# A change to a kernel

A Trainium2 kernel in Tile for eight cores. Each change is traced through the code before it is run; then its result is given, and at the end why.

## The inputs

From the reference program:

~~~python
kernel_name = 'mk_prb_d1_jaxref_r8_76b629'
~~~

The reference program's inputs, by name, type and shape, before any split over the cores:

~~~text
L0_attn_x: bfloat16 [16, 256, 128]
L0_attn_Wq: bfloat16 [128, 128]
L0_attn_bq: bfloat16 [128]
L0_attn_Wk: bfloat16 [128, 128]
L0_attn_bk: bfloat16 [128]
L0_attn_Wv: bfloat16 [128, 128]
L0_attn_bv: bfloat16 [128]
L0_attn_Wo: bfloat16 [128, 128]
L0_attn_bo: bfloat16 [128]
L0_attn_rel_emb: bfloat16 [32, 16]
L0_ffn_router_weight: bfloat16 [8, 128]
L0_ffn_router_bias: bfloat16 [8]
L0_ffn_gate_up_proj: bfloat16 [8, 512, 128]
L0_ffn_gate_up_proj_bias: bfloat16 [8, 512]
L0_ffn_down_proj: bfloat16 [8, 128, 256]
L0_ffn_down_proj_bias: bfloat16 [8, 128]
~~~

## The kernel

This version passes the check below.

~~~python
import math
from contextlib import ExitStack
import ml_dtypes
import numpy as np
import concourse.bass as bass
from concourse import mybir
from concourse.dve_ops import TENSOR_ADD_SAT
from concourse.libnrt import (
    TRN2_NUM_CORES_PER_NODE,
    PhysicalAddress,
    get_dma_mask_from_physical,
    logical_to_physical_core_id,
)
ACT = mybir.ActivationFunctionType
ALU = mybir.AluOpType
AX = mybir.AxisListType
F32 = mybir.dt.float32
BF = mybir.dt.bfloat16
H, HD, D, N, T = 16, 8, 128, 256, 512
E, I = 8, 256
SCALE = HD ** -0.5
ALPHA, LIMIT = 1.702, 7.0
SILU_CAP = ALPHA * LIMIT / (1.0 + math.exp(-ALPHA * LIMIT))
NEG = -1e30
EPS = 1e-5
LIFT = 75.0
NCORES = 8
NODE = TRN2_NUM_CORES_PER_NODE
def input_shard_spec():
    return {"L0_attn_x": (("core_a", "core_b", "hbm"), None, None)}
def _one_hot():
    n = np.arange(N)
    large = 16 + (
        np.log(np.maximum(n, 1).astype(np.float32) / 16) / math.log(128 / 16) * 16
    ).astype(np.int32)
    bucket = np.where(n < 16, n, np.minimum(large, 31))
    table = np.zeros((32, 384), np.float32)
    table[bucket, n + 127] = 1.0
    return table.astype(ml_dtypes.bfloat16)
def _constants():
    c = np.zeros((128, 524), np.float32)
    c[:, 0:128] = np.eye(128)
    c[:, 128:256] = np.eye(128)[:, ::-1]
    for r in range(128):
        h = r // 8
        c[r, 256 + 128 * (h // 8) + 64 + h % 8] = -1.0
    for r in range(64):
        c[r, 512 + r // 8] = 1.0
    for i in range(8):
        c[64 + i, 512 + i] = 1.0
        c[64 + i, 522:524] = 1.0
    return c.astype(ml_dtypes.bfloat16)
def _arms(arm):
    rank = arm.logical % NCORES
    base = arm.logical - rank
    phys = [
        logical_to_physical_core_id(base + r, arm.node_id_4, trn_type="TRN2")
        for r in range(NCORES)
    ]
    masks = [0] + [get_dma_mask_from_physical(phys[r], phys[0]) for r in range(1, NCORES)]
    return rank, phys, masks
def kernel(tc, ins, outs):
    nc = tc.nc
    pe, act, dve, pool = (
        mybir.EngineType.PE, mybir.EngineType.Activation, mybir.EngineType.DVE, mybir.EngineType.Pool,
    )
    x = ins["L0_attn_x"]
    xf = x[:, :, :].flatten_outer_dims()
    out = outs[0]
    gu = ins["L0_ffn_gate_up_proj"][:, :, :].flatten_outer_dims()
    dn = ins["L0_ffn_down_proj"][:, :, :].flatten_outer_dims()
    const_d = nc.inline_tensor(_constants(), name="constants")
    onehot_d = nc.inline_tensor(_one_hot(), name="rel_onehot")
    tz = nc.dram_tensor("rel_rows", [H, 384], BF)
    cd = nc.dram_tensor("combine_rows", [E, T], BF)
    def row(ap):
        return ap[:].rearrange("(o d) -> o d", o=1)
    with (
        tc.sbuf_pool(name="sb", bufs=1) as sb,
        tc.sbuf_pool(name="work", bufs=3) as wk,
        tc.psum_pool(name="psF", bufs=2) as psF,
        tc.psum_pool(name="psO", bufs=1) as psO,
        tc.psum_pool(name="psY", bufs=1) as psY,
        ExitStack() as late,
        tc.manual_schedule(engines={pe, act, dve, pool}),
    ):
        st = sb.tile([64, 128], BF, name="st")
        nc.vector.memset(st[:], 0.0)
        eps = sb.tile([128, 1], F32, name="eps")
        nc.vector.memset(eps[:], EPS)
        xt = sb.tile([128, 4, 128], BF, name="xt")
        nc.sync.dma_start(out=xt[:], in_=xf.rearrange("(p t) d -> p t d", t=4))
        con = sb.tile([128, 524], BF, name="con")
        nc.scalar.dma_start(out=con[:], in_=const_d[:, :])
        rel = sb.tile([32, H], BF, name="rel")
        nc.gpsimd.dma_start(out=rel[:], in_=ins["L0_attn_rel_emb"][:, :])
        oneh = sb.tile([32, 384], BF, name="oneh")
        nc.gpsimd.dma_start(out=oneh[:], in_=onehot_d[:, :])
        wst = sb.tile([128, 4, 128], BF, name="wst")
        nc.sync.dma_start(out=wst[:, 0, :], in_=ins["L0_attn_Wq"][:, :])
        nc.sync.dma_start(out=wst[:, 1, :], in_=ins["L0_attn_Wk"][:, :])
        nc.sync.dma_start(out=st[41:42, :], in_=row(ins["L0_attn_bq"]))
        nc.sync.dma_start(out=st[42:43, :], in_=row(ins["L0_attn_bk"]))
        warm = sb.tile([128, 1], F32, name="warm")
        nc.scalar.activation(warm[:], eps[:], ACT.Sqrt)
        nc.scalar.dma_start(out=wst[:, 2, :], in_=ins["L0_attn_Wv"][:, :])
        nc.gpsimd.dma_start(
            out=st[0:32, :],
            in_=ins["L0_ffn_gate_up_proj_bias"][:, :].rearrange("e (t p) -> (e t) p", p=128),
        )
        nc.gpsimd.dma_start(out=st[32:40, :], in_=ins["L0_ffn_router_weight"][:, :])
        nc.gpsimd.dma_start(out=st[40:41, :], in_=row(ins["L0_attn_bv"]))
        rb = sb.tile([128, E], BF, name="rb")
        nc.gpsimd.dma_start(out=rb[:], in_=row(ins["L0_ffn_router_bias"]).broadcast_to([128, E]))
        nc.scalar.dma_start(out=wst[:, 3, :], in_=ins["L0_attn_Wo"][:, :])
        db = sb.tile([E, 128], BF, name="db")
        nc.sync.dma_start(out=db[:], in_=ins["L0_ffn_down_proj_bias"][:, :])
        bo = sb.tile([1, 128], BF, name="bo")
        nc.sync.dma_start(out=bo[:], in_=row(ins["L0_attn_bo"]))
        guT = sb.tile([128, E * 2 * I], BF, name="guT")
        for i in range(4):
            nc.sync.dma_start_transpose(
                out=guT[:, i * 1024:(i + 1) * 1024], in_=gu[i * 1024:(i + 1) * 1024, :]
            )
        ident, flip = con[:, 0:128], con[:, 128:256]
        ones = sb.tile([1, 128], BF, name="ones")
        nc.vector.memset(ones[:], 1.0)
        zero = sb.tile([128, 1], BF, name="zero")
        nc.vector.memset(zero[:], 0.0)
        wp = sb.tile([128, 2, 2, 128], BF, name="wp")
        nc.vector.memset(wp[:], 0.0)
        va = sb.tile([128, 4, H, HD + 1], BF, name="va")
        nc.vector.memset(va[:, :, :, HD], 1.0)
        tsb = sb.tile([H, 384], BF, name="tsb")
        nc.vector.memset(tsb[:, 0:127], NEG)
        qT = sb.tile([128, 2, T], BF, name="qT")
        nc.vector.memset(qT[64:128], 0.0)
        stats = sb.tile([128, 4, 6], F32, name="stats")
        mv = sb.tile([128, 4, 2], F32, name="mv")
        for t in range(4):
            nc.vector.bn_stats(stats[:, t, :], xt[:, t, :])
        for t in range(4):
            nc.vector.bn_aggr(mv[:, t, :], stats[:, t, :])
        rstd = sb.tile([128, 4], F32, name="rstd")
        nc.scalar.activation(rstd[:], mv[:, :, 1], ACT.Sqrt, bias=eps[:])
        pt = psF.tile([H, 384], F32, name="pt", tag="F")
        nc.tensor.matmul(pt[:], lhsT=rel[:], rhs=oneh[:], start=True, stop=True)
        tmx = sb.tile([H, 2], F32, name="tmx")
        nc.vector.tensor_reduce(tmx[:, 0:1], pt[:, 127:383], axis=AX.X, op=ALU.max)
        nc.vector.tensor_scalar(tmx[:, 1:2], tmx[:, 0:1], -SCALE, None, op0=ALU.mult)
        nc.scalar.activation(tsb[:, 127:384], pt[:, 127:384], ACT.Identity, bias=tmx[:, 1:2], scale=SCALE)
        nc.scalar.activation(warm[:], eps[:], ACT.Exp)
        nc.gpsimd.dma_start(out=tz[:, :], in_=tsb[:])
        bt = sb.tile([128, H, 256], BF, name="bt")
        for h0, h1 in ((0, 2), (2, 8), (8, 16)):
            src = bass.AP(tensor=tz, offset=384 * h0, ap=[[1, 128], [384, h1 - h0], [1, 256]])
            nc.gpsimd.dma_start(out=bt[:, h0:h1, :], in_=src)
        nc.vector.reciprocal(rstd[:], rstd[:])
        xn = sb.tile([128, 4, 128], BF, name="xn")
        for t in range(4):
            nc.vector.tensor_scalar(
                xn[:, t, :], xt[:, t, :], mv[:, t, 0:1], rstd[:, t:t + 1], op0=ALU.subtract, op1=ALU.mult
            )
        wT = sb.tile([128, 4, 128], BF, name="wT")
        early = ExitStack()
        psP = early.enter_context(tc.psum_pool(name="psP", bufs=1))
        pw = psP.tile([128, 4, 128], BF, name="pw")
        pst = psO.tile([128, 2, 64], BF, name="pst", tag="O")
        for w in range(2):
            nc.tensor.transpose(pw[:, w, :], wst[:, w, :], ident)
        nc.vector.tensor_copy(wT[:, 0:2, :], pw[:, 0:2, :])
        nc.vector.tensor_copy(wp[:, :, :, 0:64], pw[:, 0:2, :].rearrange("p w (a c) -> p w a c", a=2))
        xnT = sb.tile([128, T], BF, name="xnT")
        px = psF.tile([128, T], BF, name="px", tag="F")
        for t in range(4):
            nc.tensor.transpose(px[:, t * 128:(t + 1) * 128], xn[:, t, :], ident)
        def tokens(b):
            nc.vector.tensor_copy(
                xnT[:, b * N:(b + 1) * N].rearrange("d (p t) -> d t p", t=4),
                px[:].rearrange("d (t p) -> d t p", t=4)[:, :, 64 * b:64 * b + 64],
            )
        tokens(0)
        nc.tensor.transpose(pst[:, 0, :], st[:], con[0:64, 0:64])
        nc.tensor.transpose(pst[0:64, 1, :], st[:, 64:128], con[0:64, 0:64])
        cols = sb.tile([128, 43], F32, name="cols")
        nc.vector.tensor_copy(cols[:], pst[:, 0, 0:43])
        mask = sb.tile([128, 12], F32, name="mask")
        nc.vector.tensor_copy(mask[:], con[:, 512:524])
        nc.vector.tensor_copy(mask[0:64, 8:12:2], pst[0:64, 0, 41:43])
        nc.vector.tensor_copy(mask[0:64, 9:12:2], pst[0:64, 1, 41:43])
        colb = sb.tile([128, 9], BF, name="colb")
        nc.vector.tensor_copy(colb[:], pst[:, 0, 32:41])
        tokens(1)
        qk = sb.tile([128, 2, T], BF, name="qk")
        kT = sb.tile([128, 2, T], BF, name="kT")
        km = sb.tile([128, 8, 2, T], BF, name="km")
        half = [slice(0, N), slice(N, T)]
        def packed(b):
            pqk = psF.tile([128, 2, N], F32, name="pqk", tag="F")
            for w in (1, 0):
                nc.tensor.matmul(pqk[:, w, :], lhsT=wT[:, w, :], rhs=xnT[:, half[b]], start=True, stop=True)
            for w in (1, 0):
                nc.scalar.activation(qk[:, w, half[b]], pqk[:, w, :], ACT.Identity, bias=cols[:, 41 + w:42 + w])
        def project(w, a, dst):
            nc.tensor.matmul(dst, lhsT=wp[:, w, a, :], rhs=xnT[:], start=True, stop=True)
        def project_out(w, a, src):
            r = 64 + 64 * w
            nc.scalar.activation(
                (qT, kT)[w][0:r, a, :], src[0:r], ACT.Identity, bias=mask[0:r, 8 + 2 * w + a:9 + 2 * w + a]
            )
        packed(0)
        pk0 = psP.tile([128, 512], F32, name="pk0")
        pq0 = psP.tile([128, 512], F32, name="pq0")
        project(1, 0, pk0[:])
        project(0, 0, pq0[:])
        project_out(1, 0, pk0[:])
        project_out(0, 0, pq0[:])
        for w in range(2, 4):
            nc.tensor.transpose(pw[:, w, :], wst[:, w, :], ident)
        pr = psF.tile([128, 4, E], F32, name="pr", tag="F")
        for t in range(4):
            nc.tensor.matmul(pr[:, t, :], lhsT=xnT[:, t * 128:(t + 1) * 128], rhs=colb[:, 0:8], start=True, stop=True)
        lg = sb.tile([128, 4, E], F32, name="lg")
        top = sb.tile([128, 4, 8], F32, name="top")
        sel = sb.tile([128, 4, E], F32, name="sel")
        le = sb.tile([128, 4, E], F32, name="le")
        ee = sb.tile([128, 4, E], F32, name="ee")
        es = sb.tile([128, 4], F32, name="es")
        cmb = sb.tile([128, 4, E], BF, name="cmb")
        kx = sb.tile([128, 2, T], BF, name="kx")
        pk = sb.tile([128, 2, T], BF, name="pk")
        top1 = sb.tile([128, T], BF, name="top1")
        def scan(j, b):
            op, init = ((ALU.max, NEG), (ALU.min, -NEG))[j]
            nc.vector.tensor_tensor_scan(
                kx[:, j, half[b]], zero[:].broadcast_to([128, N]), qk[:, 1, half[b]], init, op0=ALU.add, op1=op
            )
        def ends(b):
            c = half[b]
            nc.vector.tensor_tensor(pk[:, :, c], kx[:, :, c], qk[:, 0:1, c].broadcast_to([128, 2, N]), op=ALU.mult)
        def larger(b):
            c = half[b]
            nc.vector.tensor_tensor(top1[:, c], pk[:, 0, c], pk[:, 1, c], op=ALU.max)
        shifts = {}
        def shift_in(b, tiles):
            psh = psF.tile([128, 2, N], F32, name="psh", tag="F")
            for a in tiles:
                nc.tensor.matmul(
                    psh[:, a, :], lhsT=con[:, 256 + 128 * a:384 + 128 * a], rhs=top1[:, half[b]], start=True, stop=True
                )
            shifts[b] = psh
        def shift_out(b, tiles):
            psh = shifts[b]
            c = slice(tiles[0], tiles[-1] + 1)
            nc.scalar.activation(qT[64:72, c, half[b]], psh[64:72, c], ACT.Copy, bias=LIFT)
        def one_head(eng, i, a, b):
            c = half[b]
            if eng is nc.vector:
                eng.tensor_scalar(km[:, i, a, c], kT[:, a, c], mask[:, i:i + 1], None, op0=ALU.mult)
            else:
                eng.tensor_tensor(km[:, i, a, c], kT[:, a, c], mask[:, i:i + 1].broadcast_to([128, N]), op=ALU.mult)
        scan(0, 0)
        nc.vector.tensor_copy(wT[:, 2:4, :], pw[:, 2:4, :])
        pk1 = psP.tile([128, 512], F32, name="pk1")
        pq1 = psY.tile([128, 512], F32, name="pq1", tag="Y")
        project(1, 1, pk1[:])
        project(0, 1, pq1[:])
        project_out(1, 1, pk1[:])
        project_out(0, 1, pq1[:])
        pv = psO.tile([128, 4, 128], F32, name="pv", tag="O")
        for t in range(4):
            nc.tensor.matmul(pv[:, t, :], lhsT=xnT[:, t * 128:(t + 1) * 128], rhs=wT[:, 2, :], start=True, stop=True)
        early.close()
        psS = late.enter_context(tc.psum_pool(name="psS", bufs=2, reuse_waits="tile"))
        ss = []
        for i in range(8):
            one_head(nc.gpsimd, i, 1, 0)
        scan(1, 0)
        one_head(nc.vector, 0, 0, 0)
        ends(0)
        one_head(nc.vector, 1, 0, 0)
        larger(0)
        nc.vector.tensor_tensor(lg[:], pr[:], rb[:].unsqueeze(1).broadcast_to([128, 4, E]), op=ALU.add)
        one_head(nc.vector, 2, 0, 0)
        for t in range(4):
            nc.vector.max(top[:, t, :], lg[:, t, :])
        def biases(step):
            s = psS.tile([128, 2, 512], F32, name="s", tag="S")
            for j in range(2):
                h = 2 * (step % 8) + j
                nc.tensor.matmul(s[:, j, 0:256], lhsT=flip, rhs=bt[:, h, :], start=True, stop=False)
                nc.tensor.matmul(s[:, j, 256:384], lhsT=flip, rhs=bt[:, h, 0:128], start=False, stop=False)
            ss.append(s)
        def products(step):
            s, q0 = ss[step], step // 8 * N
            for j in range(2):
                h = 2 * (step % 8) + j
                a, i = h // 8, h % 8
                nc.tensor.matmul(
                    s[:, j, 0:256], lhsT=km[:, i, a, q0:q0 + 128], rhs=qT[:, a, q0:q0 + N], start=False, stop=False
                )
                nc.tensor.matmul(
                    s[:, j, 256:384], lhsT=km[:, i, a, q0 + 128:q0 + N], rhs=qT[:, a, q0 + 128:q0 + N],
                    start=False, stop=True,
                )
        biases(0)
        shift_in(0, (0,))
        shift_out(0, (0,))
        nc.vector.tensor_tensor(le[:], lg[:], top[:, :, 0:1].broadcast_to([128, 4, E]), op=ALU.subtract)
        nc.vector.tensor_tensor(sel[:], lg[:], top[:, :, 3:4].broadcast_to([128, 4, E]), op=ALU.is_ge)
        products(0)
        nc.scalar.activation(ee[:], le[:], ACT.Exp)
        one_head(nc.vector, 3, 0, 0)
        nc.vector.tensor_copy(va[:, :, :, 0:HD], pv[:].rearrange("p t (h e) -> p t h e", h=H))
        nc.vector.tensor_tensor(ee[:], ee[:], sel[:], op=ALU.mult)
        one_head(nc.vector, 4, 0, 0)
        nc.vector.reduce_sum(es[:], ee[:], axis=AX.X)
        one_head(nc.vector, 5, 0, 0)
        nc.vector.reciprocal(es[:], es[:])
        one_head(nc.vector, 6, 0, 0)
        nc.vector.tensor_tensor(cmb[:], ee[:], es[:].unsqueeze(2).broadcast_to([128, 4, E]), op=ALU.mult)
        one_head(nc.vector, 7, 0, 0)
        biases(1)
        products(1)
        pc = psF.tile([E, T], BF, name="pc", tag="F")
        for t in range(4):
            nc.tensor.transpose(pc[:, t * 128:(t + 1) * 128], cmb[:, t, :], ident)
        cS = sb.tile([E, T], BF, name="cS")
        nc.vector.tensor_scalar(cS[:], pc[:], 1.0 / ALPHA, None, op0=ALU.mult)
        nc.sync.dma_start(out=cd[:, :], in_=cS[:])
        cb = sb.tile([128, E, T], BF, name="cb")
        for j in range(2):
            nc.sync.dma_start(
                out=cb[:, 4 * j:4 * j + 4, :],
                in_=bass.AP(tensor=cd, offset=4 * j * T, ap=[[0, 128], [T, 4], [1, T]]),
            )
        dnT = sb.tile([128, 2, E * 128], BF, name="dnT")
        nc.sync.dma_start_transpose(out=dnT[:], in_=dn)
        cT = sb.tile([E, T], BF, name="cT")
        nc.vector.tensor_copy(cT[:], pc[:])
        for i in range(8):
            one_head(nc.gpsimd, i, 1, 1)
        u1 = sb.tile([128, 16, T], BF, name="u1")
        sg = sb.tile([128, 16, T], BF, name="sg")
        gb = sb.tile([128, 32], F32, name="gb")
        ub = sb.tile([128, 32], F32, name="ub")
        nc.vector.tensor_scalar(ub[:], cols[:, 0:32], 1.0, None, op0=ALU.add)
        nc.vector.tensor_scalar(gb[:], cols[:, 0:32], ALPHA, None, op0=ALU.mult)
        ups = [(e, i) for e in range(E) for i in range(2)]
        def up(step):
            e, i = ups[step]
            pu = psF.tile([128, T], F32, name="pu", tag="F")
            col = e * 2 * I + I + i * 128
            nc.tensor.matmul(pu[:], lhsT=guT[:, col:col + 128], rhs=xnT[:], start=True, stop=True)
            jc = e * 4 + 2 + i
            nc.vector.custom_op(
                TENSOR_ADD_SAT, out=u1[:, step, :], in0=pu[:],
                in1=ub[:, jc:jc + 1].broadcast_to([128, T]), s0=LIMIT + 1.0, s1=1.0 - LIMIT,
            )
            nc.gpsimd.tensor_tensor(u1[:, step, :], u1[:, step, :], cb[:, ups[step][0], :], op=ALU.mult)
        def gates(pair):
            pg = psS.tile([128, 2, 512], F32, name="pg", tag="S")
            for k in range(2):
                e, i = ups[2 * pair + k]
                col = e * 2 * I + i * 128
                nc.tensor.matmul(pg[:, k, :], lhsT=guT[:, col:col + 128], rhs=xnT[:], start=True, stop=True)
            for k in range(2):
                e, i = ups[2 * pair + k]
                jc = e * 4 + i
                nc.scalar.activation(
                    sg[:, 2 * pair + k, :], pg[:, k, :], ACT.Silu, bias=gb[:, jc:jc + 1], scale=ALPHA
                )
        oT = sb.tile([128, T], BF, name="oT")
        ll = sb.tile([128, 2, 2, H], F32, name="ll")
        y = None
        for step in range(16):
            b, hp = step // 8, step % 8
            p = wk.tile([128, 2, 384], BF, name="p", tag="P")
            nc.scalar.activation(p[:], ss[step][:, :, 0:384], ACT.Exp)
            if step == 0:
                shift_in(0, (1,))
                shift_out(0, (1,))
            if step == 1:
                packed(1)
            if step == 4:
                shift_out(1, (0, 1))
            if hp == 0:
                o = psO.tile([128, 2, H, HD + 1], F32, name="o", tag="O")
            if step == 3:
                shift_in(1, (0, 1))
            if step >= 2:
                up(step - 2)
            for j in range(2):
                h = 2 * hp + j
                v0, v1 = va[:, 2 * b, h, :], va[:, 2 * b + 1, h, :]
                nc.tensor.matmul(o[:, 0, h, :], lhsT=p[:, j, 0:128], rhs=v0, start=True, stop=True)
                nc.tensor.matmul(o[:, 1, h, :], lhsT=p[:, j, 128:256], rhs=v0, start=True, stop=False)
                nc.tensor.matmul(o[:, 1, h, :], lhsT=p[:, j, 256:384], rhs=v1, start=False, stop=True)
            if step + 2 < 16:
                biases(step + 2)
                products(step + 2)
            if step == 1:
                scan(0, 1)
                scan(1, 1)
                ends(1)
                larger(1)
                pb = psF.tile([1, 128], F32, name="pb", tag="F")
                nc.tensor.matmul(pb[:], lhsT=colb[:, 8:9], rhs=wT[:, 3, :], start=True, stop=True)
                brow = sb.tile([1, 128], BF, name="brow")
                nc.vector.tensor_tensor(brow[:], pb[:], bo[:], op=ALU.add)
            if step == 2:
                y = psY.tile([128, 4, 128], F32, name="y", tag="Y")
                nc.tensor.matmul(
                    y[:].rearrange("p t d -> p (t d)"), lhsT=ident, rhs=xt[:].rearrange("p t d -> p (t d)"),
                    start=True, stop=False,
                )
                for t in range(4):
                    nc.tensor.matmul(y[:, t, :], lhsT=cT[:, t:T:4], rhs=db[:], start=False, stop=False)
                for t in range(4):
                    nc.tensor.matmul(y[:, t, :], lhsT=ones[:], rhs=brow[:], start=False, stop=False)
            if 2 <= step < 6:
                for i in range(2 * step - 4, 2 * step - 2):
                    one_head(nc.vector, i, 0, 1)
            if hp == 7:
                nc.vector.tensor_scalar(ll[:, b], o[:, :, :, HD], 1e-30, None, op0=ALU.max)
                rl = wk.tile([128, 2, H], F32, name="rl", tag="rl")
                nc.vector.reciprocal(rl[:], ll[:, b])
                on = wk.tile([128, 2, H, HD], BF, name="on", tag="on")
                nc.vector.tensor_tensor(
                    on[:], o[:, :, :, 0:HD], rl[:].unsqueeze(3).broadcast_to([128, 2, H, HD]), op=ALU.mult
                )
                if b == 1:
                    up(14)
                    up(15)
                    gates(0)
                    gates(1)
                po = psF.tile([128, N], BF, name="po", tag="F")
                for t in range(2):
                    nc.tensor.transpose(po[:, t * 128:(t + 1) * 128], on[:, t, :, :].rearrange("p h e -> p (h e)"), ident)
                nc.vector.tensor_copy(oT[:, half[b]], po[:])
        def cap(step):
            nc.vector.tensor_scalar(sg[:, step, :], sg[:, step, :], SILU_CAP, None, op0=ALU.min)
        def down(step):
            e, i = ups[step]
            ac = wk.tile([128, T], BF, name="ac", tag="ac")
            nc.vector.tensor_tensor(ac[:], sg[:, step, :], u1[:, step, :], op=ALU.mult)
            for t in range(4):
                nc.tensor.matmul(
                    y[:, t, :], lhsT=ac[:, t:T:4], rhs=dnT[:, i, e * 128:(e + 1) * 128],
                    start=False, stop=(step == 15 and t == 3),
                )
        cap(0)
        for t in range(4):
            nc.tensor.matmul(y[:, t, :], lhsT=oT[:, t:T:4], rhs=wT[:, 3, :], start=False, stop=False)
        for step in range(16):
            if step % 2 == 0 and step // 2 + 2 < 8:
                gates(step // 2 + 2)
            if step < 15:
                cap(step + 1)
            down(step)
        every = sb.tile([128, NCORES, 4, 128], BF, name="every")
        mine = sb.tile([128, 4, 128], BF, name="mine")
        nc.gpsimd.memset(every[:], 0.0)
        nc.vector.tensor_copy(mine[:, 0:2], y[:, 0:2])
        nc.scalar.copy(mine[:, 2:4], y[:, 2:4])
        with tc.collective(replica_groups=[list(range(NCORES))], shared_outs=[every[:]], sems=1) as cc:
            (recv,) = cc.sems
            for arm in tc.SwitchCoreId([mybir.EngineType.Pool], n=4 * NODE):
                rank, phys, masks = _arms(arm)
                if rank:
                    to = PhysicalAddress.from_phys(phys[0])
                    cc.remote_dma(
                        every[:, rank], mine[:], remote_sem=recv, pid=to.pnc, routing_id=to.rid,
                        dma_engine_mask=masks[rank],
                    )
                else:
                    cc.wait_entry_barrier(synchronizes=[every[:]])
                    cc.wait_inc(recv, sum(bin(k).count("1") for k in masks), acquire=[every[:]])
        of = out[:, :, :].flatten_outer_dims().rearrange("(r p t) d -> p r t d", p=128, t=4)
        nc.scalar.dma_start(out=of[:, 0], in_=mine[:])
        nc.sync.dma_start(out=of[:, 1:NCORES], in_=every[:, 1:NCORES])
~~~

## The check

Each version is built for the chip and then run in the instruction-level simulator with its race detector on. The run must end, and the outputs must be finite and agree with the reference within bounds. A version can fail by a data race, a semaphore race, a deadlock, NaN or inf, wrong values, a read of memory that it has not written, or a refusal by the build. The simulator fills memory that was never written with NaN and refuses most reads of bytes that still belong to an earlier tile. Tile gives a tile its slot at its first write; tiles of one tag take their slots in the order in which the code first writes them, while other ready work may be reordered; a deadlock over slots is found when the kernel is built. The race detector takes semaphore waits and drains, with what follows from them, as order. Queue order serves between TensorE's matmuls and transposes, except in the row-tile case below; on another engine it does not order a compute instruction's write after an earlier compute instruction's read, whatever the distance. It also counts as data races, when nothing orders them, two engines on one PSUM bank and 32-partition quadrant, reads included; two matmuls from different row tiles of one tiling mode into one bank and quadrant; and two Pool instructions in which different Q7 cores both read or both write the same 16 partitions, the cores being counted from each operand's start partition. A wait on an engine's compute instruction covers its earlier compute instructions. Most reads of SBUF or PSUM bytes last written under another tensor's name are refused, padding included.

## Change 1, to the kernel above

~~~diff
--- before.py
+++ after.py
@@ -38,7 +38,7 @@
     table[bucket, n + 127] = 1.0
     return table.astype(ml_dtypes.bfloat16)
 def _constants():
-    c = np.zeros((128, 524), np.float32)
+    c = np.zeros((128, 780), np.float32)
     c[:, 0:128] = np.eye(128)
     c[:, 128:256] = np.eye(128)[:, ::-1]
     for r in range(128):
@@ -49,6 +49,8 @@
     for i in range(8):
         c[64 + i, 512 + i] = 1.0
         c[64 + i, 522:524] = 1.0
+    for h in range(16):
+        c[h, 524 + 128 * (h // 8) + 64 + h % 8] = 1.0
     return c.astype(ml_dtypes.bfloat16)
 def _arms(arm):
     rank = arm.logical % NCORES
@@ -90,12 +92,12 @@
         nc.vector.memset(eps[:], EPS)
         xt = sb.tile([128, 4, 128], BF, name="xt")
         nc.sync.dma_start(out=xt[:], in_=xf.rearrange("(p t) d -> p t d", t=4))
-        con = sb.tile([128, 524], BF, name="con")
+        rel = sb.tile([32, H], BF, name="rel")
+        nc.scalar.dma_start(out=rel[:], in_=ins["L0_attn_rel_emb"][:, :])
+        oneh = sb.tile([32, 384], BF, name="oneh")
+        nc.scalar.dma_start(out=oneh[:], in_=onehot_d[:, :])
+        con = sb.tile([128, 780], BF, name="con")
         nc.scalar.dma_start(out=con[:], in_=const_d[:, :])
-        rel = sb.tile([32, H], BF, name="rel")
-        nc.gpsimd.dma_start(out=rel[:], in_=ins["L0_attn_rel_emb"][:, :])
-        oneh = sb.tile([32, 384], BF, name="oneh")
-        nc.gpsimd.dma_start(out=oneh[:], in_=onehot_d[:, :])
         wst = sb.tile([128, 4, 128], BF, name="wst")
         nc.sync.dma_start(out=wst[:, 0, :], in_=ins["L0_attn_Wq"][:, :])
         nc.sync.dma_start(out=wst[:, 1, :], in_=ins["L0_attn_Wk"][:, :])
@@ -135,6 +137,10 @@
         nc.vector.memset(tsb[:, 0:127], NEG)
         qT = sb.tile([128, 2, T], BF, name="qT")
         nc.vector.memset(qT[64:128], 0.0)
+        pt = psF.tile([H, 384], F32, name="pt", tag="F")
+        nc.tensor.matmul(pt[:], lhsT=rel[:], rhs=oneh[:], start=True, stop=True)
+        nc.scalar.activation(tsb[:, 127:384], pt[:, 127:384], ACT.Copy, scale=SCALE)
+        nc.gpsimd.dma_start(out=tz[:, :], in_=tsb[:])
         stats = sb.tile([128, 4, 6], F32, name="stats")
         mv = sb.tile([128, 4, 2], F32, name="mv")
         for t in range(4):
@@ -143,19 +149,16 @@
             nc.vector.bn_aggr(mv[:, t, :], stats[:, t, :])
         rstd = sb.tile([128, 4], F32, name="rstd")
         nc.scalar.activation(rstd[:], mv[:, :, 1], ACT.Sqrt, bias=eps[:])
-        pt = psF.tile([H, 384], F32, name="pt", tag="F")
-        nc.tensor.matmul(pt[:], lhsT=rel[:], rhs=oneh[:], start=True, stop=True)
-        tmx = sb.tile([H, 2], F32, name="tmx")
-        nc.vector.tensor_reduce(tmx[:, 0:1], pt[:, 127:383], axis=AX.X, op=ALU.max)
-        nc.vector.tensor_scalar(tmx[:, 1:2], tmx[:, 0:1], -SCALE, None, op0=ALU.mult)
-        nc.scalar.activation(tsb[:, 127:384], pt[:, 127:384], ACT.Identity, bias=tmx[:, 1:2], scale=SCALE)
         nc.scalar.activation(warm[:], eps[:], ACT.Exp)
-        nc.gpsimd.dma_start(out=tz[:, :], in_=tsb[:])
+        tmx = sb.tile([H, 1], F32, name="tmx")
+        nc.vector.tensor_reduce(tmx[:], pt[:, 127:383], axis=AX.X, op=ALU.max)
         bt = sb.tile([128, H, 256], BF, name="bt")
         for h0, h1 in ((0, 2), (2, 8), (8, 16)):
             src = bass.AP(tensor=tz, offset=384 * h0, ap=[[1, 128], [384, h1 - h0], [1, 256]])
             nc.gpsimd.dma_start(out=bt[:, h0:h1, :], in_=src)
         nc.vector.reciprocal(rstd[:], rstd[:])
+        tmb = sb.tile([H, 1], BF, name="tmb")
+        nc.vector.tensor_scalar(tmb[:], tmx[:], -SCALE, None, op0=ALU.mult)
         xn = sb.tile([128, 4, 128], BF, name="xn")
         for t in range(4):
             nc.vector.tensor_scalar(
@@ -217,7 +220,11 @@
         project_out(0, 0, pq0[:])
         for w in range(2, 4):
             nc.tensor.transpose(pw[:, w, :], wst[:, w, :], ident)
-        pr = psF.tile([128, 4, E], F32, name="pr", tag="F")
+        pr = psF.tile([128, 5, E], F32, name="pr", tag="F")
+        for a in range(2):
+            nc.tensor.matmul(
+                pr[:, 4, a:a + 1], lhsT=con[0:H, 524 + 128 * a:652 + 128 * a], rhs=tmb[:], start=True, stop=True
+            )
         for t in range(4):
             nc.tensor.matmul(pr[:, t, :], lhsT=xnT[:, t * 128:(t + 1) * 128], rhs=colb[:, 0:8], start=True, stop=True)
         lg = sb.tile([128, 4, E], F32, name="lg")
@@ -251,8 +258,10 @@
             shifts[b] = psh
         def shift_out(b, tiles):
             psh = shifts[b]
-            c = slice(tiles[0], tiles[-1] + 1)
-            nc.scalar.activation(qT[64:72, c, half[b]], psh[64:72, c], ACT.Copy, bias=LIFT)
+            for a in tiles:
+                nc.scalar.activation(
+                    qT[64:72, a, half[b]], psh[64:72, a], ACT.Identity, bias=lb[64:72, a:a + 1]
+                )
         def one_head(eng, i, a, b):
             c = half[b]
             if eng is nc.vector:
@@ -260,6 +269,7 @@
             else:
                 eng.tensor_tensor(km[:, i, a, c], kT[:, a, c], mask[:, i:i + 1].broadcast_to([128, N]), op=ALU.mult)
         scan(0, 0)
+        scan(1, 0)
         nc.vector.tensor_copy(wT[:, 2:4, :], pw[:, 2:4, :])
         pk1 = psP.tile([128, 512], F32, name="pk1")
         pq1 = psY.tile([128, 512], F32, name="pq1", tag="Y")
@@ -275,12 +285,13 @@
         ss = []
         for i in range(8):
             one_head(nc.gpsimd, i, 1, 0)
-        scan(1, 0)
+        ends(0)
+        lb = sb.tile([128, 2], F32, name="lb")
+        nc.vector.tensor_scalar(lb[:], pr[:, 4, 0:2], LIFT, None, op0=ALU.add)
         one_head(nc.vector, 0, 0, 0)
-        ends(0)
         one_head(nc.vector, 1, 0, 0)
         larger(0)
-        nc.vector.tensor_tensor(lg[:], pr[:], rb[:].unsqueeze(1).broadcast_to([128, 4, E]), op=ALU.add)
+        nc.vector.tensor_tensor(lg[:], pr[:, 0:4, :], rb[:].unsqueeze(1).broadcast_to([128, 4, E]), op=ALU.add)
         one_head(nc.vector, 2, 0, 0)
         for t in range(4):
             nc.vector.max(top[:, t, :], lg[:, t, :])
@@ -459,23 +470,25 @@
                 cap(step + 1)
             down(step)
         every = sb.tile([128, NCORES, 4, 128], BF, name="every")
-        mine = sb.tile([128, 4, 128], BF, name="mine")
+        mine = [sb.tile([128, 2, 128], BF, name=f"mine{k}") for k in range(2)]
         nc.gpsimd.memset(every[:], 0.0)
-        nc.vector.tensor_copy(mine[:, 0:2], y[:, 0:2])
-        nc.scalar.copy(mine[:, 2:4], y[:, 2:4])
+        nc.vector.tensor_copy(mine[0][:], y[:, 0:2])
+        nc.scalar.copy(mine[1][:], y[:, 2:4])
         with tc.collective(replica_groups=[list(range(NCORES))], shared_outs=[every[:]], sems=1) as cc:
             (recv,) = cc.sems
             for arm in tc.SwitchCoreId([mybir.EngineType.Pool], n=4 * NODE):
                 rank, phys, masks = _arms(arm)
                 if rank:
                     to = PhysicalAddress.from_phys(phys[0])
-                    cc.remote_dma(
-                        every[:, rank], mine[:], remote_sem=recv, pid=to.pnc, routing_id=to.rid,
-                        dma_engine_mask=masks[rank],
-                    )
+                    for k in range(2):
+                        cc.remote_dma(
+                            every[:, rank, 2 * k:2 * k + 2], mine[k][:], remote_sem=recv, pid=to.pnc,
+                            routing_id=to.rid, dma_engine_mask=masks[rank],
+                        )
                 else:
                     cc.wait_entry_barrier(synchronizes=[every[:]])
-                    cc.wait_inc(recv, sum(bin(k).count("1") for k in masks), acquire=[every[:]])
+                    cc.wait_inc(recv, 2 * sum(bin(k).count("1") for k in masks), acquire=[every[:]])
         of = out[:, :, :].flatten_outer_dims().rearrange("(r p t) d -> p r t d", p=128, t=4)
-        nc.scalar.dma_start(out=of[:, 0], in_=mine[:])
+        for k in range(2):
+            nc.scalar.dma_start(out=of[:, 0, 2 * k:2 * k + 2], in_=mine[k][:])
         nc.sync.dma_start(out=of[:, 1:NCORES], in_=every[:, 1:NCORES])
~~~

### Trace

1. Hunks in order.
- `_constants`: 524 to 780 columns, with ones at `c[h, 524 + 128 * (h // 8) + 64 + h % 8]`.
- `rel` and `oneh` loads move from the Pool queue to the Activation queue, ahead of `con`, which becomes `[128, 780]`.
- The `pt` matmul, the `tsb` activation (now Copy with `scale=SCALE`, no bias) and the `tz` store move before `bn_stats`.
- `tmx` becomes `[H, 1]`, reduced after the activation; new `tmb` `[H, 1]` BF holds `-SCALE * tmx`.
- `pr` becomes `[128, 5, E]`, with two one-column matmuls into row 4.
- `shift_out` becomes one Identity activation per tile `a`, with bias `lb`.
- `scan(1, 0)` and `ends(0)` move earlier; new `lb` `[128, 2]` F32; `lg` reads `pr[:, 0:4, :]`.
- `mine` is split into two tiles, with two remote DMAs per sender, a doubled wait and two output DMAs.

2. New constants. For h=0 the column is 588, which is 64 within block 524:652. For h=7 it is 595, row 71. For h=8 it is 524+128+64=716, which is 64 within block 652:780. For h=15 it is 723, row 71, and 723 < 780. The width 524+256=780 matches. The DMA fills all of `con`, so `con[0:H, 524 + 128 * a:652 + 128 * a]` is written before use. `pr[64+i, 4, a]` therefore equals `tmb[8a+i]`, and the other partitions get 0.

3. Does the early `pt` have its sources? `rel` and `oneh` are loaded whole on the Activation queue before it, and the matmul waits for both. ACT order is: three loads, `warm` Sqrt, two loads, Copy on `pt`, Sqrt for `rstd`, Exp. Copy needs only the PE matmul, which needs only the two loads, so no cycle arises. Every tile in the early block is allocated above its use: `tsb` is created and its columns 0:127 set by DVE before. The store reads all 384 columns: 0:127 from DVE and 127:384 from ACT, so it is fully written.

4. Could ACT and DVE now read `pt`'s bank together? Formerly ACT waited for `tmx`, a DVE result; that dependency is gone. The Copy reads `pt[:, 127:384]` and the reduction reads `pt[:, 127:383]`, both in quadrant 0 of one bank, and the Trainium skill on PSUM counts ACT and DVE reads of one bank and quadrant as a collision. Tile, however, records any same-bank pair of two engines on one tensor as a dependency. The Copy comes first in the code, so DVE waits for it. Closed by that tracking, since both accesses are on the tile `pt`.

5. Slots of tag F, two of them: `pt` slot 0, `px` slot 1, `pqk` after `pt`, `pr` after `px`.
- `pt` is released by the Copy and the reduction. The reduction stands on DVE after `bn_aggr`, well before `tokens(0)`, and needs nothing from `pqk`.
- `px` is released by `tokens(1)`.
- `pr` waits for that and for `tmb`, which DVE writes straight after `reciprocal(rstd)`. `rstd` comes from ACT after the Copy.
- `psh` takes the slot of `pqk`, whose readers are the two ACT `packed(0)` outputs. A further F tile after `psh` needs `pr` released by `lg`, and `lg`, on DVE, stands above `biases(0)` in the code.

No instruction needs one behind it.

6. The two matmuls into `pr[:, 4, a:a + 1]`. The stationary operand is `[16, 128]` and the moving one `[16, 1]`, both BF, in SBUF, from partition 0. The output is one fp32 column at byte 128 or 132 of the bank; the tile is 160 bytes. Each has `start=True`. Can a later start destroy them? The PSUM page of the Trainium skill says that the first-matmul flag clears bits and not data, and nothing accumulates into `pr`, so the values stay.

Row tiles: K=16 at partition 0 for both, then K=128. Both small ones use the same row tile, and the full-array ones have no second row tile in their mode. That is not a pair of different row tiles of one mode.

7. `lb`. DVE writes `lb[:]` from `pr[:, 4, 0:2]`; both columns hold 128 written partitions. Only one tensor input is in PSUM. The function `shift_out` names `lb` before it exists, but the first call comes after `biases(0)`, and `lb` is assigned above that. The bias `lb[64:72, a:a + 1]` is fp32 `[8, 1]`, and its partitions match `psh[64:72, a]` and `qT[64:72, a, half[b]]`. For b=0, tiles (0,) then (1,); for b=1, both. Each call reads only the psh columns its `shift_in` wrote. Columns 2:8 of row 4 of `pr` are unwritten, but `lg` now reads rows 0:4 and matches the `[128, 4, E]` shape.

8. Arithmetic of the moved maximum. Formerly every bias entry was `SCALE*b - SCALE*max`. Now it is `SCALE*b`, and `qT[64+i]` holds `LIFT - bound + tmb`. `kT` rows 64 to 71 are 1, as `wp` columns 64: are zero and the mask bias adds 1; `km` keeps only row 64+i. So head h = 8a+i gets `lb[64+i, a]` = 75 - SCALE*max of head 8a+i. The sum is unchanged.

Rounding: `tmb` and `qT` are rounded in BF, but the error is one constant for all keys of a query and cancels in the normalisation. The bias table itself is now rounded around its own value, not around its distance from the maximum; that error is relative, at BF precision. The exponent bound stays near 75, below fp32 overflow near 88. The masked entries remain NEG, so Exp gives 0. Column 383 of the table holds zero instead of -max; `bt` reads at most 127+255=382, so it is never used.

9. DVE reorder. `scan(1, 0)` needs `qk[:, 1, 0:256]`, which ACT writes in `packed(0)`, as `scan(0, 0)` does. `ends(0)` needs both scans and `qk[:, 0]`, from the same `packed(0)`. The copy of `pw[:, 2:4]` is only later: PE waits for `wT[:, 2]` at `pv`, after `project(1, 1)` and `project(0, 1)`. Neither scan waits on those. `lb` waits for `pr`, which PE issues before `pk1`. `larger(0)` still follows `ends(0)` and precedes `shift_in(0, (0,))`. No cycle.

10. SBUF growth: `con` 512 bytes per partition, others tiny. A sum is skipped.

11. The split `mine`. Do the two tiles share a slot in `bufs=1`? They carry distinct names, `mine0` and `mine1`; no tag is given. If the list comprehension gave them one tag, the ACT copy would wait for readers behind it. With the explicit name serving as the default tag, as elsewhere in `sb`, they are separate; the builder's default is not printed for this form, so a small doubt remains. DVE writes all of `mine[0]` from `y[:, 0:2]`, ACT all of `mine[1]` from `y[:, 2:4]`. Those two engines share the bank of `y`, again ordered by Tile's bank tracking.

12. The remote transfers. Ranks 1 to 7 each send k=0 into `every[:, rank, 0:2]` and k=1 into `every[:, rank, 2:4]`, together the whole region of the rank. Shapes are `[128, 2, 128]` both sides. One DMA of a rank raised `recv` by the popcount of its mask in the passing count, so two raise it by twice that, matching `2 * sum(...)`. Can a partial set satisfy the wait? The wait equals the total of all 14 transfers, so it is met only when every increment is in. The generator's `k` is its own variable and iterates masks. Receivers' memset of `every` is covered by the entry barrier, whose arguments are unchanged.

13. Output. Rank 0's rows go by two DMAs to `of[:, 0, 0:2]` and `of[:, 0, 2:4]`, disjoint, each waiting for its own `mine[k]`. `every[:, 1:NCORES]` is read after `acquire=[every[:]]`.

14. Weighing. The riskiest new access is the simultaneous ACT and DVE reading of `pt`, closed by the bank dependency on that tile with the Copy first. The lesser doubts are the default tag of the `mine` tiles and the second remote DMA per arm; the count agrees and the names differ. The forecast is that the version passes.

Verdict before the run: it passes the check (chance of passing: 84 in 100).

### Result

The version passed the check.

## Why change 1 passed

A near version read memory that it had not written, or went out of bounds:

~~~text
concourse.bass_interp.WorkerFailure: Worker process crashed during simulation: 1 (exit code 1), 2 (exit code 1), 3 (exit code 1), 4 (exit code 1), 5 (exit code 1), 6 (exit code 1), 7 (exit code 1), 8 (exit code 1)
Worker 1 raised RuntimeError: Attempt to read data for sbuf tensor wT_189 (id: 31) accessed memory that's uninitialized
(The other workers' errors are in this exception's `raised`, and on stderr.)
~~~

From that version to this one:

~~~diff
--- before.py
+++ after.py
@@ -270,4 +270,6 @@
                 eng.tensor_tensor(km[:, i, a, c], kT[:, a, c], mask[:, i:i + 1].broadcast_to([128, N]), op=ALU.mult)
         scan(0, 0)
+        scan(1, 0)
+        nc.vector.tensor_copy(wT[:, 2:4, :], pw[:, 2:4, :])
         pk1 = psP.tile([128, 512], F32, name="pk1")
         pq1 = psY.tile([128, 512], F32, name="pq1", tag="Y")
@@ -284,6 +286,4 @@
         for i in range(8):
             one_head(nc.gpsimd, i, 1, 0)
-        scan(1, 0)
-        nc.vector.tensor_copy(wT[:, 2:4, :], pw[:, 2:4, :])
         ends(0)
         lb = sb.tile([128, 2], F32, name="lb")
~~~

The easiest place to break was the DVE reorder. `scan(1, 0)` moves up, and the lines after it must not carry `nc.vector.tensor_copy(wT[:, 2:4, :], pw[:, 2:4, :])` past its reader. That reader is the `pv` loop, whose matmuls take `rhs=wT[:, 2, :]`. In this version the copy stands directly after `scan(1, 0)` and before `pk1`, so it is written in the code ahead of the `pv` loop, and Tile makes the matmuls wait for it.

The near version put the same copy after the `one_head(nc.gpsimd, i, 1, 0)` loop, below the `pv` matmuls. Only `wT[:, 0:2, :]` had been written by then. A dependency runs from an earlier write in program order, so no wait could help: the read of `wT[:, 2, :]` met uninitialized bytes, as the message says of `wT_189`. The message names the tensor, not the reader; in the code the `pv` matmuls are the only readers of `wT[:, 2:4, :]` above the moved copy. The rule, from the message and the check, is that bytes must be written before they are read.

The other risks also close. `lb` is assigned before the first `shift_out`, the two one-column matmuls write all 128 partitions of both columns that `lb` reads, and the doubled count equals two transfers from each sender.

The trace in hindsight. The forecast was right. Step 9 holds the deciding point, but only in part: it says "PE waits for `wT[:, 2]` at `pv`" and never states that the copy must precede the `pv` loop in the code.

In step 5, "`pr` waits for that and for `tmb`" holds: by the slot order (`pt`, `px`, `pqk`, `pr`) the slot is that of `px`, freed by `tokens(1)`, and `tmb` is the moving operand of the first matmuls into `pr`.

Step 11 rested on a guess about default tags for the `mine` tiles; the pass settles that they do not deadlock. Step 4's bank ordering is settled for the simulator only; no chip run is shown.

To carry over. When vector work is reordered around a copy out of PSUM, find the first matmul that reads the copied columns and check that the copy still stands above it in the code.
